# A change to a kernel

A Trainium2 kernel in raw Bass. Each change is traced through the code before it is run; then its result is given, and at the end why.

## The inputs

From the reference program:

~~~python
kernel_name = 'mk_vit_tower_cls_d1_tok_img768_r4_8ad60f'
~~~

The reference program's inputs, by name, type and shape:

~~~text
x: float32 [64, 3, 224, 224]
cls_tok: float32 [1, 1, 192]
L0_tok_W: float32 [192, 768]
L0_tok_b: float32 [192]
L0_attn_W_in: float32 [192, 768]
L0_attn_conv_w: float32 [4, 384, 384]
L0_attn_conv_b: float32 [384]
L0_attn_W_x: float32 [384, 32]
L0_attn_W_dt: float32 [384, 384]
L0_attn_b_dt: float32 [384]
L0_attn_A_log: float32 [384, 16]
L0_attn_D: float32 [384]
L0_attn_W_out: float32 [384, 192]
L0_attn_gamma: float32 [192]
L0_attn_beta: float32 [192]
L0_ffn_switch_w: float32 [192, 8]
L0_ffn_switch_b: float32 [8]
L0_ffn_w1: float32 [8, 192, 768]
L0_ffn_b1: float32 [8, 768]
L0_ffn_w2: float32 [8, 768, 192]
L0_ffn_b2: float32 [8, 192]
~~~

## The kernel

This version passes the check below. Parts that the changes do not touch are left out, as marked.

~~~python
from contextlib import ExitStack
import concourse.bass as bass
from concourse import mybir
F32 = mybir.dt.float32
I32 = mybir.dt.int32
BF16 = mybir.dt.bfloat16
U32 = mybir.dt.uint32
ALU = mybir.AluOpType
ACT = mybir.ActivationFunctionType
AX = mybir.AxisListType
ds = bass.ds
P = 128
IMAGES = 64
PAIRS = IMAGES // 2
PATCHES = 196
L = PATCHES + 1
TOK = IMAGES * L
N2 = 2 * L
H0 = 99
HSTEP = L - H0
DIM = 192
# ... lines 22 to 25 left out
MB = INNER // P
NS = 16
# ... lines 28 to 43 left out
SP = 4
NG = NS // SP
NQ = P // 32
UNITS = MB * NG
# ... lines 48 to 54 stand in the diff
ARENA = 43800
W_HI = FF + FF // 2
W_DOWN = KF * DIM
def need(eng, sem, count):
    if not isinstance(count, int) or count > 0:
        eng.wait_ge(sem, count)
def build(nc, x, cls_tok, tok_w, tok_b, w_inx, w_zlo, w_zhi, conv_w, conv_b, w_x, w_dt, b_dt, a_log, d_skip, w_out, gamma,
          beta, sw_w, sw_b, w_pack, b2, out):
# ... lines 63 to 69 stand in the diff
        def sem(name):
# ... lines 71 to 78 left out
        pick = sb("pick", [P, 2 * NG, P], BF16)
# ... lines 80 to 113 left out
        ob = carve(H0, 4, DIM)
        t_lo = carve(P, 2, L + 3)
        t_hi = carve(P, 2, L + 3)
        xz = [carve(P, 2 * MB, N2) for _ in range(2)]
        spv = carve(P, MB, N2)
# ... lines 119 to 125 stand in the diff
        y = carve(P, MB, N2)
        hb_at = at[0]
        hb = [carve(P, NQ, N2) for _ in range(BUFS)]
# ... lines 129 to 133 left out
        rs1, rs2, rs3 = (carve(H0, 4) for _ in range(3))
        nb1, nb2, nb3 = (carve(H0, 4) for _ in range(3))
# ... lines 136 to 157 left out
        before = carve(H0, H0)
# ... lines 159 to 184 left out
        banks = ctx.enter_context(nc.psum_tensor("banks", [P, 8 * 512], F32))
# ... lines 186 to 207 left out
        s_h = sem("h_ready")
# ... lines 209 to 213 left out
        s_trf_copied = sem("front_transposes_copied")
        s_gmm = sem("front_product_done")
        s_gev = sem("front_product_copied")
        s_x = sem("x_ready")
# ... lines 218 to 222 left out
        s_cb = sem("c_spread")
        s_spa = sem("softplus_abs")
        s_spe = sem("softplus_exp")
        s_spt = sem("softplus_rounded")
        s_spc = sem("softplus_rest")
        s_spl = sem("softplus_ln")
        s_spd = sem("softplus_sum")
# ... lines 230 to 235 left out
        s_cc = sem("c_copied")
        s_pow = [sem(f"deviation_ready{i}") for i in range(3)]
        s_var = [sem(f"variance_ready{i}") for i in range(3)]
        s_ddu = sem("delta_du_stored")
        s_rep = [sem(f"delta_du_spread{m}") for m in range(MB)]
        s_oev = sem("out_product_copied")
        s_dx = sem("skip_product_done")
        s_onorm = sem("out_normalised")
# ... lines 244 to 248 left out
        s_rs2 = sem("rstd2_ready")
# ... lines 250 to 258 left out
        s_trb_copied = sem("back_transposes_copied")
        s_lgmm = sem("logits_product_done")
        s_lg = sem("logits_ready")
# ... lines 262 to 289 left out
        s_put = [sem(f"tile_rows_stored{i}") for i in range(2)]
# ... lines 291 to 299 stand in the diff
            r = g % 2
# ... lines 301 to 305 left out
        def _(sp):
# ... lines 307 to 319 left out
            def load_patches(n):
                need(sp, s_tokmm, 2 * n)
                sp.dma_start(patches[:, :, :, 1:L], x[ds(n, 1)].rearrange("o p k b n -> (o p) k b n")
                             if not isinstance(n, int) else x[n]).then_inc(s_patch, 16)
            def store_rows(n, r):
                sp.wait_ge(s_rows, n + 1)
                t = rows_dram[ds(n * N2, N2), :].rearrange("(b t) d -> t b d", b=2)
                v = rows[r].rearrange("p (b f) d -> p b f d", f=2)
                sp.dma_start(t[0:H0], v[:, :, 0, :]).then_inc(s_stored[r], 16)
                sp.dma_start(t[H0:L], v[1:H0, :, 1, :]).then_inc(s_stored[r], 16)
# ... lines 330 to 367 stand in the diff
            sp.dma_start(slot_id, slot_dram.rearrange("(p c) o -> p (c o)", p=P)).then_inc(s_slot, 16)
            def load_expert(k, g):
# ... lines 370 to 372 left out
                sp.dma_start(wp[g], w_pack[ds(e, 1)].rearrange("o p n -> (o p) n")).then_inc(s_w[g], 16)
                sp.dma_start(b2r[g], b2[ds(e, 1), :].rearrange("o n -> (o n)").partition_broadcast(P)).then_inc(s_w[g], 16)
            sp.wait_ge(s_tex, 1)
# ... lines 376 to 394 left out
        def _(pool):
# ... lines 396 to 401 left out
            def rstd(n, which):
# ... lines 403 to 412 left out
            def times_c(n, r, u):
                pool.wait_ge(s_scan, 2 * (UNITS * n + u + 1))
                pool.wait_ge(s_cc, NG * n + u % NG + 1)
                v = hb[u % BUFS]
# ... lines 417 to 423 stand in the diff
                need(pool, s_stored[r], 16 * (n - r))
                pool.tensor_tensor(rows[r][:, :, 0:DIM], h[r][:, :, :], bet[:, :].unsqueeze(1).to_broadcast([H0, 4, DIM]),
                                   ALU.add).then_inc(s_hbeta, 1)
            def apply_gamma(n):
                pool.wait_ge(s_onorm, n + 1)
                pool.tensor_tensor(ob[:, :, :], ob[:, :, :], gam[:, :].unsqueeze(1).to_broadcast([H0, 4, DIM]),
                                   ALU.mult).then_inc(s_gam, 1)
            def add_residual(n, r):
# ... lines 432 to 494 stand in the diff
            pool.memset(before, 1.0).then_inc(s_pool0, 1)
# ... lines 496 to 559 left out
        def _(act):
# ... lines 561 to 563 left out
            act.activation(neg_a[:, :], neg_a[:, :], ACT.Copy, scale=-1.0).then_inc(s_nega, 1)
            def decays(n, k):
                m, g = k // (2 * NG), k // 2 % NG
                if k % (2 * NG) == 0:
                    act.wait_ge(s_rep[m], REP * (n + 1))
                need(act, s_scan, 2 * UNITS * n + k - 1)
# ... lines 570 to 576 stand in the diff
            def normalise(n, dst, src, rs, nb, s_rs, s_out, cs):
                if cs[0] == 0:
# ... lines 579 to 583 left out
            def front_norm(n, r):
                need(act, s_trf, 2 * n)
                normalise(n, lambda c: hn[:, c, :], lambda c: h[r][:, c, :], rs1, nb1, s_rs1, s_hn, range(4))
            def copy_out(n, o, b):
# ... lines 588 to 597 stand in the diff
                          range(4))
# ... lines 599 to 616 stand in the diff
                        need(act, s_du, n - 1)
                    ins = act.activation(xz[r][:, t, :], src, ACT.Identity, bias=cb[:, t:t + 1])
# ... lines 619 to 634 left out
                ins.then_inc(s_gev, 1)
            def middle_bc(n, r):
# ... lines 637 to 649 stand in the diff
                need(act, s_ddu, DDU * n)
                act.activation(du[:, :, :], spe[:, :, :], ACT.Ln, bias=1.0).then_inc(s_spl, 1)
            def copy_back_t(n, o, b):
# ... lines 653 to 733 stand in the diff
                need(act, s_scat[r], 16 * 8 * ((t - r) // 2) if isinstance(t, int) else 64 * (t - r))
                act.activation(sidx[r], desti[:, ds(t * 8, 8)], ACT.Copy)
                act.activation(sval[r], ids[:, ds(t * 8, 8)], ACT.Copy).then_inc(s_dest[r], 1)
# ... lines 737 to 770 left out
        def _(pe):
# ... lines 772 to 782 left out
            def tok(n, o, b):
# ... lines 784 to 791 left out
            def front_t(n, o, b):
                pe.wait_ge(s_hn, n + 1)
                v = kbank(FT[b], o)
                for f in (1, 0):
                    c = f * HSTEP
# ... lines 797 to 804 stand in the diff
                    pe.matmul(v[:, 0:N2], v_lo[:, k, c], t_lo[:, :, k:k + L], start=(k == 0), stop=False)
# ... lines 806 to 826 stand in the diff
            def spread_b(n, r, u):
                if u == 0:
# ... lines 829 to 837 stand in the diff
                    need(pe, s_yev, MB * n + m)
                    pe.wait_ge(s_x, n + 1)
                    pe.matmul(ps_y[:, 0:N2], skip[:, m, :], xz[r][:, m, :], start=True, stop=False,
                              skip_group_check=True).then_inc(s_dx, 1)
                pe.wait_ge(s_mulp, UNITS * n + u + 1)
                for q in range(NQ):
                    mm = pe.matmul(ps_y[q * 32:(q + 1) * 32, 0:N2], gather_q[:, :], hb[u % BUFS][:, q, :], start=False,
                                   stop=(g == NG - 1), skip_group_check=True)
                mm.then_inc(s_ysum, 1)
# ... lines 847 to 853 stand in the diff
                        mm = pe.matmul(v[0:H0, f * DIM:(f + 1) * DIM], y[:, k, c:c + H0], wout[:, k, :], start=(k == 0),
                                       stop=(k == MB - 1))
# ... lines 856 to 862 stand in the diff
                    mm = pe.transpose(v[0:DLO, (2 + f) * H0:(3 + f) * H0], src[:, P:DIM], ident[0:H0, 0:H0])
                mm.then_inc(s_trb, 1)
            def router(n, o):
                pe.wait_ge(s_trb_copied, 2 * (n + 1))
                for c in range(4):
                    v = kbank(ROUTE, o)[0:H0, c * E:(c + 1) * E]
# ... lines 869 to 1023 stand in the diff
# ... lines 1024 to 1027 left out
            pe.wait_ge(s_lg, PAIRS)
# ... lines 1029 to 1088 left out
        def _(dve):
# ... lines 1090 to 1109 left out
            dve.memset(pick[:, :, :], 0.0).then_inc(s_pick, 1)
# ... lines 1111 to 1118 left out
# ... lines 1119 to 1129 stand in the diff
# ... lines 1130 to 1138 left out
            def front_stats(n, r):
                stats(n, lambda c: h[r][:, c, :], st1, mv1, s_h, 2 * (n + 1), s_rs1, s_st1, s_mv1)
            def bx(n, u):
                m = u // NG
                if u % NG == 0:
# ... lines 1144 to 1150 stand in the diff
                if k % 2 == 0:
                    dve.wait_ge(s_bx, UNITS * n + k // 2 + 1)
                v = hb[k // 2 % BUFS].rearrange("p q t -> p (q t)")[:, k % 2 * 2 * N2:(k % 2 + 1) * 2 * N2]
                dve.tensor_tensor_scan(v, decay[k % 2], v, 0.0, ALU.mult, ALU.add).then_inc(s_scan, 1)
            def last_bc(n, r):
                v = slice(P - 2 * NS, P)
                dve.wait_ge(s_bcmid, n + 1)
                dve.tensor_tensor(bc3[r][v], bcf[v], bc3[r][v], ALU.subtract).then_inc(s_bc3, 1)
            def take_y(n, r, m):
# ... lines 1160 to 1164 left out
            def out_stats(n):
                stats(n, lambda c: ob[:, c, :], st2, mv2, s_oev, 2 * (n + 1), s_rs2, s_st2, s_mv2)
            def row_stats(n, r):
                stats(n, lambda c: rows[r][:, c, 0:DIM], st3, mv3, s_h2, n + 1, s_rs3, s_st3, s_mv3)
            def take_logits(n, o):
                dve.wait_ge(s_lgmm, n + 1)
                dve.tensor_tensor(logits[:, ds(4 * n, 4), :], kbank(ROUTE, o)[0:H0, 0:4 * E].rearrange(
                    "p (c e) -> p c e", c=4), swb[:, :].unsqueeze(1).to_broadcast([H0, 4, E]), ALU.add).then_inc(s_lg, 1)
            def softplus_t(n):
# ... lines 1174 to 1228 stand in the diff
# ... lines 1229 to 1434 left out
~~~

## The check

Each version is built for the chip and then run in the instruction-level simulator with its race detector on. The run must end, and the outputs must be finite and agree with the reference within bounds. A version can fail by a data race, a semaphore race, a deadlock, NaN or inf, wrong values, a read of memory that it has not written, or a refusal by the build. The simulator fills memory that was never written with NaN and refuses most reads of bytes that still belong to an earlier tile.

## Change 1, to the kernel above

~~~diff
--- before.py
+++ after.py
@@ -48,7 +48,7 @@
 BUFS = 6
 LAG = 3
 REP = 16 * SP
-DDU = 16 * MB * NQ
+DDU = 16 * MB
 PIECES = (0, 2, 3)
 POOL0 = 5
 POOL_SET = 8 + 2 * GRING
@@ -63,7 +63,7 @@
     rows_dram = nc.dram_tensor("rows_scratch", (TOK, 2 * DIM), F32, kind="Internal").ap()
     slot_dram = nc.dram_tensor("slot_scratch", (SLOTS, 1), I32, kind="Internal").ap()
     gate_dram = nc.dram_tensor("gate_scratch", (TOK, 2), F32, kind="Internal").ap()
-    ddu_dram = nc.dram_tensor("delta_du_scratch", (2, MB, 32, 2, NQ, N2), F32, kind="Internal").ap()
+    ddu_dram = nc.dram_tensor("delta_du_scratch", (2, MB, NQ, 32, 2 * N2), F32, kind="Internal").ap()
     with ExitStack() as ctx:
         def sb(name, shape, dt=F32):
             return ctx.enter_context(nc.sbuf_tensor(name, shape, dt))
@@ -119,7 +119,7 @@
         spe = carve(P, MB, N2)
         ddu = carve(P, MB, 2, N2)
         delta, du = ddu[:, :, 0, :], ddu[:, :, 1, :]
-        rep = [carve(P, 2, NQ, N2) for _ in range(MB)]
+        rep = [carve(P, NQ, 2, N2) for _ in range(MB)]
         bcf = carve(P, N2)
         c_rep = [carve(P, NG, N2) for _ in range(2)]
         bc3 = [carve(P, L).bitcast(BF16) for _ in range(2)]
@@ -291,9 +291,11 @@
         CLEAR = 5
         CONSTS = 20
         BC, DT, Z = MB, MB + 1, 2 * MB + 1
-        OUT, BT, ROUTE = 3, 20, 22
-        TOKS, FT, CS = (10, 11), (16, 17), (14, 15, 18, 19)
         K_OF = (0, 1, 2, 5, 6, 7, 8, 9, 12, 13)
+        MADE = (1, 2, 3, 4, 5, 6, 7, 8, 9, 10)
+        TAKEN = (1, 2, 3, 4, 5, 6, 7, 8, 9, 10)
+        OUT, TOKS, FT = (3, 4), (10, 11), (16, 17)
+        BT, CS, ROUTE = (20, 21), (14, 15, 18, 19), 22
         def kbank(k, odd):
             return ps_k2[(k + odd) % 2]
         def hidden_part(g, f):
@@ -330,38 +332,37 @@
             def store_ddu(n, r):
                 sp.wait_ge(s_du, n + 1)
                 for m in range(MB):
-                    for q in range(NQ):
-                        sp.dma_start(ddu_dram[r, m, :, :, q, :], ddu[q * 32:(q + 1) * 32, m]).then_inc(s_ddu, 16)
+                    sp.dma_start(ddu_dram[r, m].rearrange("q c x -> (q c) x"),
+                                 ddu[:, m].rearrange("p c t -> p (c t)")).then_inc(s_ddu, 16)
                 sp.wait_ge(s_ddu, DDU * (n + 1))
                 sp.wait_ge(s_clsrow, 16)
             def load_rep(n, r, m):
                 need(sp, s_scan, 2 * UNITS * (n - 1) + 2 * NG * (m + 1))
                 for j in range(SP):
-                    sp.dma_start(rep[m][j * 32:(j + 1) * 32], ddu_dram[r, m]).then_inc(s_rep[m], 16)
-            def body(i, r, front, tok):
-                if tok:
+                    sp.dma_start(rep[m][j * 32:(j + 1) * 32].rearrange("p q c t -> p q (c t)"),
+                                 ddu_dram[r, m].rearrange("q c x -> c q x")).then_inc(s_rep[m], 16)
+            def body(i, r, on):
+                o = 1 - r
+                if 2 in on:
                     load_patches(i + 2)
-                load_rep(i, r, 2)
-                if front:
-                    store_ddu(i + 1, 1 - r)
-                    load_rep(i + 1, 1 - r, 0)
-                    load_rep(i + 1, 1 - r, 1)
-                if not isinstance(i, int) or i >= 1:
-                    store_rows(i - 1, 1 - r)
+                if 0 in on:
+                    load_rep(i, r, 2)
+                if 1 in on:
+                    store_ddu(i + 1, o)
+                if 1 in on:
+                    load_rep(i + 1, o, 0)
+                if 1 in on:
+                    load_rep(i + 1, o, 1)
+                if -1 in on:
+                    store_rows(i - 1, o)
             sp.wait_ge(s_dve0, 1)
-            load_patches(0)
-            load_patches(1)
-            store_ddu(0, 0)
-            load_rep(0, 0, 0)
-            load_rep(0, 0, 1)
-            for i in range(4):
-                body(i, i % 2, True, True)
+            for i in range(-2, 4):
+                body(i, i % 2, range(-i, PAIRS - i))
             with sp.Fori(4, PAIRS - 3, 2) as i:
-                body(i, 0, True, True)
-                body(i + 1, 1, True, True)
-            body(PAIRS - 2, 0, True, False)
-            body(PAIRS - 1, 1, False, False)
-            store_rows(PAIRS - 1, 1)
+                body(i, 0, range(-4, 4))
+                body(i + 1, 1, range(-4, 4))
+            for i in range(PAIRS - 2, PAIRS + 2):
+                body(i, i % 2, range(-i, PAIRS - i))
             for b in range(2):
                 sp.wait_ge(s_scat[b], 16 * COLS // 2)
             sp.wait_ge(s_fill, 16)
@@ -417,7 +418,7 @@
                 pool.tensor_tensor(v[:, :, :], v[:, :, :], c_rep[r][:, u % NG].unsqueeze(1).to_broadcast([P, NQ, N2]),
                                    ALU.mult).then_inc(s_mulp, 1)
             def rest_bc(n, r):
-                pool.wait_ge(s_gev, 10 * n + BC + 1)
+                pool.wait_ge(s_gev, 10 * n + TAKEN[BC])
                 pool.tensor_tensor(bcf, bcf, bc3[r], ALU.subtract).then_inc(s_bcrest, 1)
             def fill_rows(n, r):
                 pool.wait_ge(s_h, 2 * (n + 1))
@@ -432,63 +433,58 @@
                 pool.wait_ge(s_gam, n + 1)
                 pool.wait_ge(s_hbeta, n + 1)
                 pool.tensor_tensor(rows[r][:, :, 0:DIM], rows[r][:, :, 0:DIM], ob[:, :, :], ALU.add).then_inc(s_h2, 1)
-            def softplus_rest(n):
+            def softplus_sum(n):
                 pool.wait_ge(s_spe, n + 1)
                 pool.tensor_tensor(spv[:, :, :], spv[:, :, :], spe[:, :, :], ALU.add).then_inc(s_spd, 1)
+            def softplus_rest(n):
                 pool.wait_ge(s_spd, n + 1)
                 pool.wait_ge(s_spt, n + 1)
                 pool.tensor_tensor(spv[:, :, :], spv[:, :, :], delta[:, :, :], ALU.subtract).then_inc(s_spc, 1)
-            def make_delta(n, r):
+            def make_delta(n):
                 pool.wait_ge(s_spl, n + 1)
                 pool.wait_ge(s_spc, n + 1)
                 pool.tensor_tensor(delta[:, :, :], spv[:, :, :], du[:, :, :], ALU.add).then_inc(s_delta, 1)
+            def make_du(n, r):
+                pool.wait_ge(s_x, n + 1)
                 pool.wait_ge(s_delta, n + 1)
                 pool.tensor_tensor(du[:, :, :], delta[:, :, :], xz[r][:, 0:MB, :], ALU.mult).then_inc(s_du, 1)
-            def body(i, r, front, tokens):
-                back = not isinstance(i, int) or i >= 1
+            def body(i, r, on):
                 o = 1 - r
-                n = i + 1
                 for u in range(UNITS):
-                    if back and u == 5:
+                    if -1 in on and u == 5:
                         rstd(i - 1, 2)
-                    if front and u == 7:
-                        softplus_rest(n)
-                    if tokens and u == 9:
+                    if 1 in on and u == 7:
+                        softplus_sum(i + 1)
+                    if 1 in on and u == 7:
+                        softplus_rest(i + 1)
+                    if 2 in on and u == 9:
                         rstd(i + 2, 1)
-                    if u:
+                    if 0 in on and u > 0:
                         times_c(i, r, u - 1)
-                    elif back:
+                    if -1 in on and u == 0:
                         times_c(i - 1, o, UNITS - 1)
-                    if u == 2:
+                    if 0 in on and u == 2:
                         fill_rows(i, r)
-                    if front and u == 5:
-                        rest_bc(n, o)
-                    if front and u == 7:
-                        make_delta(n, o)
-                    if back and u == 8:
+                    if 1 in on and u == 5:
+                        rest_bc(i + 1, o)
+                    if 1 in on and u == 7:
+                        make_delta(i + 1)
+                    if 1 in on and u == 7:
+                        make_du(i + 1, o)
+                    if -1 in on and u == 8:
                         apply_gamma(i - 1)
+                    if -1 in on and u == 8:
                         add_residual(i - 1, o)
-                    if back and u == 10:
+                    if -1 in on and u == 10:
                         rstd(i - 1, 3)
             pool.wait_ge(s_pool0, POOL0)
-            rstd(0, 1)
-            rstd(1, 1)
-            rest_bc(0, 0)
-            softplus_rest(0)
-            make_delta(0, 0)
-            for i in range(4):
-                body(i, i % 2, True, True)
+            for i in range(-2, 4):
+                body(i, i % 2, range(-i, PAIRS - i))
             with pool.Fori(4, PAIRS - 3, 2) as i:
-                body(i, 0, True, True)
-                body(i + 1, 1, True, True)
-            body(PAIRS - 2, 0, True, False)
-            body(PAIRS - 1, 1, False, False)
-            n = PAIRS - 1
-            times_c(n, 1, UNITS - 1)
-            rstd(n, 2)
-            apply_gamma(n)
-            add_residual(n, 1)
-            rstd(n, 3)
+                body(i, 0, range(-4, 4))
+                body(i + 1, 1, range(-4, 4))
+            for i in range(PAIRS - 2, PAIRS + 2):
+                body(i, i % 2, range(-i, PAIRS - i))
             pool.wait_ge(s_stored[0], 16 * PAIRS)
             pool.wait_ge(s_stored[1], 16 * PAIRS)
             pool.wait_ge(s_lg, PAIRS)
@@ -570,7 +566,7 @@
                 for f in range(2):
                     q = k % 2 * 2 + f
                     c = (m * NG + g) * NQ + q
-                    d = rep[m][:, 0, q, :].rearrange("p (b t) -> p b t", b=2)[:, :, 1:L]
+                    d = rep[m][:, q, 0, :].rearrange("p (b t) -> p b t", b=2)[:, :, 1:L]
                     o = decay[k % 2][:, f * N2:(f + 1) * N2].rearrange("p (b t) -> p b t", b=2)[:, :, 1:L]
                     ins = act.activation(o, d, ACT.Exp, scale=neg_a[:, c:c + 1])
                 ins.then_inc(s_a, 1)
@@ -588,10 +584,10 @@
                 act.wait_ge(s_opmm, 2 * n + b + 1)
                 if b == 0:
                     need(act, s_h2, n)
-                act.activation(ob[:, 2 * b:2 * b + 2, :].rearrange("p f d -> p (f d)"), kbank(OUT + b, o)[0:H0, 0:2 * DIM],
+                act.activation(ob[:, 2 * b:2 * b + 2, :].rearrange("p f d -> p (f d)"), kbank(OUT[b], o)[0:H0, 0:2 * DIM],
                                ACT.Copy).then_inc(s_oev, 1)
-            def out_norm(n, cs):
-                normalise(n, lambda c: ob[:, c, :], lambda c: ob[:, c, :], rs2, nb2, s_rs2, s_onorm, cs)
+            def out_norm(n):
+                normalise(n, lambda c: ob[:, c, :], lambda c: ob[:, c, :], rs2, nb2, s_rs2, s_onorm, range(4))
             def row_norm(n, r):
                 need(act, s_trb, 2 * (n - 1))
                 normalise(n, lambda c: rows[r][:, c, DIM:2 * DIM], lambda c: rows[r][:, c, 0:DIM], rs3, nb3, s_rs3, s_rows,
@@ -599,18 +595,18 @@
             def copy_front_t(n, o, b):
                 act.wait_ge(s_trf, 2 * n + b + 1)
                 if b == 0:
-                    need(act, s_gmm, 10 * n)
+                    need(act, s_gmm, 10 * (n - 1) + max(*MADE[0:MB], *MADE[Z:]))
                 v = kbank(FT[b], o)
                 act.activation(t_lo[:, b, 1:L + 1], v[:, 0:L], ACT.Copy)
                 act.activation(t_hi[0:DLO, b, 1:L + 1], v[0:DLO, L:2 * L], ACT.Copy)
                 act.activation(t_hi[DLO:P, b, 0:L], v[0:DLO, L:2 * L], ACT.Copy).then_inc(s_trf_copied, 1)
-            def copy_c(n, r, g):
+            def copy_c(n, r, o, g):
                 act.wait_ge(s_cb, NG * n + g + 1)
                 need(act, s_mulp, UNITS * (n - 1))
-                act.activation(c_rep[r][:, g], kbank(CS[g], 1 - r)[:, 0:N2], ACT.Copy).then_inc(s_cc, 1)
-            def copy_product(n, r, t):
-                act.wait_ge(s_gmm, 10 * n + t + 1)
-                src = kbank(K_OF[t], 1 - r)[:, 0:N2]
+                act.activation(c_rep[r][:, g], kbank(CS[g], o)[:, 0:N2], ACT.Copy).then_inc(s_cc, 1)
+            def copy_product(n, r, o, t):
+                act.wait_ge(s_gmm, 10 * n + MADE[t])
+                src = kbank(K_OF[t], o)[:, 0:N2]
                 if t < BC:
                     if t == 0:
                         need(act, s_dx, MB * (n - 1))
@@ -637,13 +633,13 @@
                 act.wait_ge(s_bcrest, n + 1)
                 act.activation(bc3[r][DLO:P], bcf[DLO:P], ACT.Copy).then_inc(s_bcmid, 1)
             def silu_x(n, r):
-                act.wait_ge(s_gev, 10 * n + BC)
+                act.wait_ge(s_gev, 10 * n + max(TAKEN[0:MB]))
                 act.activation(xz[r][:, 0:MB, :], xz[r][:, 0:MB, :], ACT.Silu).then_inc(s_x, 1)
             def silu_z(n, r):
-                act.wait_ge(s_gev, 10 * (n + 1))
+                act.wait_ge(s_gev, 10 * n + max(TAKEN[Z:]))
                 act.activation(xz[r][:, MB:2 * MB, :], xz[r][:, MB:2 * MB, :], ACT.Silu).then_inc(s_z, 1)
             def softplus_exp(n):
-                act.wait_ge(s_gev, 10 * n + Z)
+                act.wait_ge(s_gev, 10 * n + max(TAKEN[DT:Z]))
                 act.activation(spe[:, :, :], spe[:, :, :], ACT.Exp, scale=-1.0).then_inc(s_spe, 1)
             def softplus_ln(n):
                 act.wait_ge(s_spe, n + 1)
@@ -653,81 +649,78 @@
                 act.wait_ge(s_trb, 2 * n + b + 1)
                 if b == 0:
                     need(act, s_lgmm, n)
-                v = kbank(BT + b, o)
+                v = kbank(BT[b], o)
                 act.activation(h2_lo[:, 2 * b:2 * b + 2, :], v[:, 0:2 * H0], ACT.Copy)
                 act.activation(h2_hi[0:DLO, 2 * b:2 * b + 2, :], v[0:DLO, 2 * H0:4 * H0], ACT.Copy).then_inc(s_trb_copied, 1)
-            def body(i, r, front, tokens):
-                back = not isinstance(i, int) or i >= 1
+            def body(i, r, on):
                 o = 1 - r
-                n = i + 1
                 for k in range(2 * UNITS):
-                    decays(i, k)
-                    if front:
-                        for t in {3: (0,), 5: (1,), 7: (2,), 10: (BC,), 11: (DT,), 12: (DT + 1,), 13: (DT + 2,),
-                                  14: (Z,), 17: (Z + 1,), 18: (Z + 2,)}.get(k, ()):
-                            copy_product(n, o, t)
-                        if k == 7:
-                            silu_x(n, o)
-                    if k == 7:
+                    if 0 in on:
+                        decays(i, k)
+                    if 1 in on and k == 3:
+                        copy_product(i + 1, o, r, 0)
+                    if 1 in on and k == 5:
+                        copy_product(i + 1, o, r, 1)
+                    if 1 in on and k == 7:
+                        copy_product(i + 1, o, r, 2)
+                    if 1 in on and k == 7:
+                        silu_x(i + 1, o)
+                    if 0 in on and k == 7:
                         silu_z(i, r)
-                    if back and k in (8, 9):
-                        copy_out(i - 1, r, k - 8)
-                    if front and k == 12:
-                        middle_bc(n, o)
-                    if front and k == 14:
-                        softplus_exp(n)
-                    if front and k == 15:
-                        softplus_ln(n)
-                    if back and k == 16:
-                        out_norm(i - 1, range(4))
-                    if tokens and k == 19:
+                    if -1 in on and k == 8:
+                        copy_out(i - 1, r, 0)
+                    if -1 in on and k == 9:
+                        copy_out(i - 1, r, 1)
+                    if 1 in on and k == 10:
+                        copy_product(i + 1, o, r, BC)
+                    if 1 in on and k == 11:
+                        copy_product(i + 1, o, r, DT)
+                    if 1 in on and k == 12:
+                        copy_product(i + 1, o, r, DT + 1)
+                    if 1 in on and k == 12:
+                        middle_bc(i + 1, o)
+                    if 1 in on and k == 13:
+                        copy_product(i + 1, o, r, DT + 2)
+                    if 1 in on and k == 14:
+                        copy_product(i + 1, o, r, Z)
+                    if 1 in on and k == 14:
+                        softplus_exp(i + 1)
+                    if 1 in on and k == 15:
+                        softplus_ln(i + 1)
+                    if -1 in on and k == 16:
+                        out_norm(i - 1)
+                    if 1 in on and k == 17:
+                        copy_product(i + 1, o, r, Z + 1)
+                    if 1 in on and k == 18:
+                        copy_product(i + 1, o, r, Z + 2)
+                    if 2 in on and k == 19:
                         front_norm(i + 2, r)
-                    if front and k == 20:
-                        copy_c(n, o, 0)
-                        copy_c(n, o, 1)
-                    if tokens and k == 21:
+                    if 1 in on and k == 20:
+                        copy_c(i + 1, o, r, 0)
+                    if 1 in on and k == 20:
+                        copy_c(i + 1, o, r, 1)
+                    if 2 in on and k == 21:
                         copy_front_t(i + 2, r, 0)
+                    if 2 in on and k == 21:
                         copy_front_t(i + 2, r, 1)
-                    if back and k == 22:
+                    if -1 in on and k == 22:
                         row_norm(i - 1, o)
-                    if front and k == 23:
-                        copy_c(n, o, 2)
-                        copy_c(n, o, 3)
-                    if back and k == 23:
+                    if 1 in on and k == 23:
+                        copy_c(i + 1, o, r, 2)
+                    if 1 in on and k == 23:
+                        copy_c(i + 1, o, r, 3)
+                    if -1 in on and k == 23:
                         copy_back_t(i - 1, r, 0)
+                    if -1 in on and k == 23:
                         copy_back_t(i - 1, r, 1)
             act.wait_ge(s_dve0, CLEAR)
-            front_norm(0, 0)
-            copy_front_t(0, 0, 0)
-            copy_front_t(0, 0, 1)
-            for t in range(10):
-                if t == BC:
-                    silu_x(0, 0)
-                copy_product(0, 0, t)
-                if t == BC:
-                    middle_bc(0, 0)
-                if t == Z - 1:
-                    softplus_exp(0)
-                    softplus_ln(0)
-            for g in range(NG):
-                copy_c(0, 0, g)
-            front_norm(1, 1)
-            copy_front_t(1, 1, 0)
-            copy_front_t(1, 1, 1)
-            for i in range(4):
-                body(i, i % 2, True, True)
+            for i in range(-2, 4):
+                body(i, i % 2, range(-i, PAIRS - i))
             with act.Fori(4, PAIRS - 3, 2) as i:
-                body(i, 0, True, True)
-                body(i + 1, 1, True, True)
-            body(PAIRS - 2, 0, True, False)
-            body(PAIRS - 1, 1, False, False)
-            n = PAIRS - 1
-            copy_out(n, 0, 0)
-            copy_out(n, 0, 1)
-            out_norm(n, range(4))
-            row_norm(n, 1)
-            copy_back_t(n, 0, 0)
-            copy_back_t(n, 0, 1)
+                body(i, 0, range(-4, 4))
+                body(i + 1, 1, range(-4, 4))
+            for i in range(PAIRS - 2, PAIRS + 2):
+                body(i, i % 2, range(-i, PAIRS - i))
             act.wait_ge(s_exin, 1)
             act.activation(ex, ex, ACT.Exp).then_inc(s_exout, 1)
             def batch(t, r):
@@ -797,8 +790,8 @@
                     pe.transpose(v[:, c:c + H0], hn[:, 2 * b + f, 0:P], ident[0:H0, 0:H0])
                     mm = pe.transpose(v[0:DLO, L + c:L + c + H0], hn[:, 2 * b + f, P:DIM], ident[0:H0, 0:H0])
                 mm.then_inc(s_trf, 1)
-            def conv(n, r, t):
-                v = kbank(K_OF[t], 1 - r)
+            def conv(n, r, o, t):
+                v = kbank(K_OF[t], o)
                 c = slice(t * P, (t + 1) * P)
                 pe.wait_ge(s_trf_copied, 2 * (n + 1))
                 for k in range(TAPS):
@@ -806,21 +799,23 @@
                 for k in range(2):
                     mm = pe.matmul(v[:, 0:N2], v_hi[:, k, c], t_hi[:, :, 2 * k:2 * k + L], start=False, stop=(k == 1))
                 mm.then_inc(s_gmm, 1)
-            def bc(n, r):
-                v = kbank(K_OF[BC], 1 - r)
+            def bc(n, r, o):
+                v = kbank(K_OF[BC], o)
                 pe.wait_ge(s_x, n + 1)
                 for k in range(MB):
                     mm = pe.matmul(v[:, 0:N2], wx[:, k].rearrange("p c n -> p (c n)"), xz[r][:, k, :], start=(k == 0),
                                    stop=(k == MB - 1))
                 mm.then_inc(s_gmm, 1)
-            def dt(n, r, t):
-                v = kbank(K_OF[t], 1 - r)
+            def dt(n, r, o, t):
+                v = kbank(K_OF[t], o)
+                pe.wait_ge(s_x, n + 1)
                 c = slice((t - DT) * P, (t - DT + 1) * P)
                 for k in range(MB):
                     mm = pe.matmul(v[:, 0:N2], wdt[:, k, c], xz[r][:, k, :], start=(k == 0), stop=(k == MB - 1))
                 mm.then_inc(s_gmm, 1)
-            def z(n, r, t):
-                v = kbank(K_OF[t], 1 - r)
+            def z(n, r, o, t):
+                v = kbank(K_OF[t], o)
+                pe.wait_ge(s_trf_copied, 2 * (n + 1))
                 c = slice((t - Z) * P, (t - Z + 1) * P)
                 pe.matmul(v[:, 0:N2], wz_lo[:, c], t_lo[:, :, 1:L + 1], start=True, stop=False)
                 pe.matmul(v[:, 0:N2], wz_hi[:, c], t_hi[:, :, 1:L + 1], start=False, stop=True).then_inc(s_gmm, 1)
@@ -829,9 +824,9 @@
                     pe.wait_ge(s_bc3, n + 1)
                 need(pe, s_bx, UNITS * n + u)
                 pe.matmul(ps_b[:, 0:N2], pick[:, u % NG, :], bc3[r], start=True, stop=True).then_inc(s_bb, 1)
-            def spread_c(n, r, g):
+            def spread_c(n, r, o, g):
                 pe.wait_ge(s_bc3, n + 1)
-                pe.matmul(kbank(CS[g], 1 - r)[:, 0:N2], pick[:, NG + g, :], bc3[r], start=True, stop=True).then_inc(s_cb, 1)
+                pe.matmul(kbank(CS[g], o)[:, 0:N2], pick[:, NG + g, :], bc3[r], start=True, stop=True).then_inc(s_cb, 1)
             def state_sum(n, r, u):
                 m, g = u // NG, u % NG
                 if g == 0:
@@ -847,7 +842,7 @@
             def out_product(n, o, b):
                 if b == 0:
                     pe.wait_ge(s_yev, MB * (n + 1))
-                v = kbank(OUT + b, o)
+                v = kbank(OUT[b], o)
                 for f in range(2):
                     c = b * L + f * HSTEP
                     for k in range(MB):
@@ -856,7 +851,7 @@
                 mm.then_inc(s_opmm, 1)
             def back_t(n, r, o, b):
                 pe.wait_ge(s_rows, n + 1)
-                v = kbank(BT + b, o)
+                v = kbank(BT[b], o)
                 for f in range(2):
                     src = rows[r][:, 2 * b + f, DIM:2 * DIM]
                     pe.transpose(v[:, f * H0:(f + 1) * H0], src[:, 0:P], ident[0:H0, 0:H0])
@@ -869,155 +864,145 @@
                     pe.matmul(v, h2_lo[:, c, :], sww_lo[:, :], start=True, stop=False)
                     mm = pe.matmul(v, h2_hi[:, c, :], sww_hi[:, :], start=False, stop=True)
                 mm.then_inc(s_lgmm, 1)
-            def body(i, r, front, tokens):
-                back = not isinstance(i, int) or i >= 1
+            def body(i, r, on):
                 o = 1 - r
-                n = i + 1
                 for u in range(UNITS):
-                    if u + 1 < UNITS:
+                    if 0 in on and u + 1 < UNITS:
                         spread_b(i, r, u + 1)
-                    elif front:
-                        spread_b(n, o, 0)
-                    if u >= LAG:
+                    if 1 in on and u + 1 == UNITS:
+                        spread_b(i + 1, o, 0)
+                    if 0 in on and u >= LAG:
                         state_sum(i, r, u - LAG)
-                    elif back:
+                    if -1 in on and u < LAG:
                         state_sum(i - 1, o, UNITS + u - LAG)
-                    if front and u == 0:
-                        need(pe, s_cc, NG * (i + 1))
-                        need(pe, s_trb_copied, 2 * (i - 1))
-                        conv(n, o, 0)
-                    if front and u == 1:
-                        need(pe, s_lg, i - 1)
-                        conv(n, o, 1)
-                    if front and u == 2:
-                        pe.wait_ge(s_gev, 10 * n + 1)
-                        conv(n, o, 2)
-                    if back and u == 3:
-                        if front:
-                            pe.wait_ge(s_gev, 10 * n + 2)
+                    if 1 in on and u == 0:
+                        if -2 in on:
+                            pe.wait_ge(s_trb_copied, 2 * (i - 2) + 2)
+                        elif 0 in on:
+                            pe.wait_ge(s_cc, NG * i + 4)
                         else:
-                            pe.wait_ge(s_cc, NG * n)
-                            pe.wait_ge(s_lg, i - 1)
+                            pe.wait_ge(s_trf_copied, 2 * (i + 1) + 2)
+                        conv(i + 1, o, r, 0)
+                    if 1 in on and u == 1:
+                        if -2 in on:
+                            pe.wait_ge(s_lg, i - 2 + 1)
+                        elif 0 in on:
+                            pe.wait_ge(s_cc, NG * i + 3)
+                        else:
+                            pe.wait_ge(s_trf_copied, 2 * (i + 1) + 1)
+                        conv(i + 1, o, r, 1)
+                    if 1 in on and u == 2:
+                        pe.wait_ge(s_gev, 10 * (i + 1) + 1)
+                        conv(i + 1, o, r, 2)
+                    if -1 in on and u == 3:
+                        if 1 in on:
+                            pe.wait_ge(s_gev, 10 * (i + 1) + 2)
+                        else:
+                            pe.wait_ge(s_lg, i - 2 + 1)
                         out_product(i - 1, r, 0)
-                        if front:
-                            pe.wait_ge(s_gev, 10 * n + 3)
+                    if -1 in on and u == 3:
+                        if 1 in on:
+                            pe.wait_ge(s_gev, 10 * (i + 1) + 3)
+                        else:
+                            pe.wait_ge(s_trb_copied, 2 * (i - 2) + 2)
                         out_product(i - 1, r, 1)
-                    if front and u == 4:
-                        need(pe, s_oev, 2 * i - 1)
-                        bc(n, o)
-                        need(pe, s_oev, 2 * i)
-                        dt(n, o, DT)
-                    if front and u == 5:
-                        pe.wait_ge(s_gev, 10 * n + BC + 1)
-                        dt(n, o, DT + 1)
-                        pe.wait_ge(s_gev, 10 * n + DT + 1)
-                        dt(n, o, DT + 2)
-                    if front and u == 6:
-                        pe.wait_ge(s_gev, 10 * n + DT + 2)
-                        z(n, o, Z)
-                    if tokens and u == 6:
-                        pe.wait_ge(s_gev, 10 * n + DT + 3)
+                    if 1 in on and u == 4:
+                        if -1 in on:
+                            pe.wait_ge(s_oev, 2 * (i - 1) + 1)
+                        else:
+                            pe.wait_ge(s_gev, 10 * (i + 1) + 2)
+                        bc(i + 1, o, r)
+                    if 1 in on and u == 4:
+                        if -1 in on:
+                            pe.wait_ge(s_oev, 2 * (i - 1) + 2)
+                        else:
+                            pe.wait_ge(s_gev, 10 * (i + 1) + 3)
+                        dt(i + 1, o, r, DT)
+                    if 1 in on and u == 5:
+                        pe.wait_ge(s_gev, 10 * (i + 1) + 4)
+                        dt(i + 1, o, r, DT + 1)
+                    if 1 in on and u == 5:
+                        pe.wait_ge(s_gev, 10 * (i + 1) + 5)
+                        dt(i + 1, o, r, DT + 2)
+                    if 1 in on and u == 6:
+                        pe.wait_ge(s_gev, 10 * (i + 1) + 6)
+                        z(i + 1, o, r, Z)
+                    if 2 in on and u == 6:
+                        if 1 in on:
+                            pe.wait_ge(s_gev, 10 * (i + 1) + 7)
                         tok(i + 2, r, 0)
-                    if tokens and u == 7:
-                        pe.wait_ge(s_gev, 10 * n + Z + 1)
+                    if 2 in on and u == 7:
+                        if 1 in on:
+                            pe.wait_ge(s_gev, 10 * (i + 1) + 8)
                         tok(i + 2, r, 1)
-                    if front and u == 8:
-                        if tokens:
+                    if 1 in on and u == 8:
+                        if 2 in on:
                             pe.wait_ge(s_h, 2 * (i + 2) + 1)
                         else:
-                            pe.wait_ge(s_gev, 10 * n + DT + 3)
-                        z(n, o, Z + 1)
-                        if tokens:
-                            pe.wait_ge(s_h, 2 * (i + 3))
+                            pe.wait_ge(s_gev, 10 * (i + 1) + 7)
+                        z(i + 1, o, r, Z + 1)
+                    if 1 in on and u == 8:
+                        if 2 in on:
+                            pe.wait_ge(s_h, 2 * (i + 2) + 2)
                         else:
-                            pe.wait_ge(s_gev, 10 * n + Z + 1)
-                        z(n, o, Z + 2)
-                    if front and u == 9:
-                        pe.wait_ge(s_gev, 10 * n + Z + 2)
-                        spread_c(n, o, 0)
-                        pe.wait_ge(s_gev, 10 * n + Z + 3)
-                        spread_c(n, o, 1)
-                    if tokens and u == 10:
-                        pe.wait_ge(s_cc, NG * n + 1)
+                            pe.wait_ge(s_gev, 10 * (i + 1) + 8)
+                        z(i + 1, o, r, Z + 2)
+                    if 1 in on and u == 9:
+                        pe.wait_ge(s_gev, 10 * (i + 1) + 9)
+                        spread_c(i + 1, o, r, 0)
+                    if 1 in on and u == 9:
+                        pe.wait_ge(s_gev, 10 * (i + 1) + 10)
+                        spread_c(i + 1, o, r, 1)
+                    if 2 in on and u == 10:
+                        if 1 in on:
+                            pe.wait_ge(s_cc, NG * (i + 1) + 1)
+                        else:
+                            pe.wait_ge(s_h, 2 * (i + 2) + 1)
                         front_t(i + 2, r, 0)
-                        pe.wait_ge(s_cc, NG * n + 2)
+                    if 2 in on and u == 10:
+                        if 1 in on:
+                            pe.wait_ge(s_cc, NG * (i + 1) + 2)
+                        else:
+                            pe.wait_ge(s_h, 2 * (i + 2) + 2)
                         front_t(i + 2, r, 1)
-                    if front and u == 11:
-                        if tokens:
+                    if 1 in on and u == 11:
+                        if 2 in on:
                             pe.wait_ge(s_trf_copied, 2 * (i + 2) + 1)
                         else:
-                            pe.wait_ge(s_cc, NG * n + 1)
-                        spread_c(n, o, 2)
-                        if tokens:
-                            pe.wait_ge(s_trf_copied, 2 * (i + 3))
+                            pe.wait_ge(s_cc, NG * (i + 1) + 1)
+                        spread_c(i + 1, o, r, 2)
+                    if 1 in on and u == 11:
+                        if 2 in on:
+                            pe.wait_ge(s_trf_copied, 2 * (i + 2) + 2)
                         else:
-                            pe.wait_ge(s_cc, NG * n + 2)
-                        spread_c(n, o, 3)
-                    if back and u == 11:
-                        if front:
-                            pe.wait_ge(s_cc, NG * n + 3)
+                            pe.wait_ge(s_cc, NG * (i + 1) + 2)
+                        spread_c(i + 1, o, r, 3)
+                    if -1 in on and u == 11:
+                        if 1 in on:
+                            pe.wait_ge(s_cc, NG * (i + 1) + 3)
                         else:
-                            pe.wait_ge(s_oev, 2 * i)
+                            pe.wait_ge(s_oev, 2 * (i - 1) + 2)
                         back_t(i - 1, o, r, 0)
-                        if front:
-                            pe.wait_ge(s_cc, NG * n + 4)
+                    if -1 in on and u == 11:
+                        if 1 in on:
+                            pe.wait_ge(s_cc, NG * (i + 1) + 4)
+                        else:
+                            pe.wait_ge(s_oev, 2 * (i - 1) + 1)
                         back_t(i - 1, o, r, 1)
+                    if -1 in on and u == 11:
+                        pe.wait_ge(s_trb_copied, 2 * (i - 1) + 1)
                         router(i - 1, r)
             pe.wait_ge(s_const, 16 * CONSTS)
             pe.wait_ge(s_pool0, POOL0)
             pe.wait_ge(s_dve0, CLEAR)
             pe.wait_ge(s_vcopy, VPROD)
-            tok(0, 0, 0)
-            tok(0, 0, 1)
-            pe.wait_ge(s_h, 2)
-            tok(1, 1, 0)
-            tok(1, 1, 1)
-            pe.wait_ge(s_h, 4)
-            front_t(0, 0, 0)
-            front_t(0, 0, 1)
-            conv(0, 0, 0)
-            conv(0, 0, 1)
-            pe.wait_ge(s_gev, 1)
-            conv(0, 0, 2)
-            bc(0, 0)
-            dt(0, 0, DT)
-            pe.wait_ge(s_gev, BC + 1)
-            dt(0, 0, DT + 1)
-            pe.wait_ge(s_gev, DT + 1)
-            dt(0, 0, DT + 2)
-            pe.wait_ge(s_gev, DT + 2)
-            z(0, 0, Z)
-            pe.wait_ge(s_gev, Z + 1)
-            z(0, 0, Z + 1)
-            z(0, 0, Z + 2)
-            pe.wait_ge(s_gev, Z + 2)
-            spread_c(0, 0, 0)
-            pe.wait_ge(s_gev, Z + 3)
-            spread_c(0, 0, 1)
-            pe.wait_ge(s_cc, 2)
-            spread_c(0, 0, 2)
-            spread_c(0, 0, 3)
-            pe.wait_ge(s_cc, 4)
-            front_t(1, 1, 0)
-            front_t(1, 1, 1)
-            spread_b(0, 0, 0)
-            for i in range(4):
-                body(i, i % 2, True, True)
+            for i in range(-2, 4):
+                body(i, i % 2, range(-i, PAIRS - i))
             with pe.Fori(4, PAIRS - 3, 2) as i:
-                body(i, 0, True, True)
-                body(i + 1, 1, True, True)
-            body(PAIRS - 2, 0, True, False)
-            body(PAIRS - 1, 1, False, False)
-            n = PAIRS - 1
-            for u in range(UNITS - LAG, UNITS):
-                state_sum(n, 1, u)
-            pe.wait_ge(s_lg, n)
-            out_product(n, 0, 0)
-            out_product(n, 0, 1)
-            pe.wait_ge(s_oev, 2 * PAIRS)
-            back_t(n, 1, 0, 0)
-            back_t(n, 1, 0, 1)
-            router(n, 0)
+                body(i, 0, range(-4, 4))
+                body(i + 1, 1, range(-4, 4))
+            for i in range(PAIRS - 2, PAIRS + 2):
+                body(i, i % 2, range(-i, PAIRS - i))
             def rank(src):
                 for half in range(2):
                     v = src.rearrange("p e c -> p (e c)")[:, half * 512:(half + 1) * 512]
@@ -1119,11 +1104,11 @@
             for m in range(MB):
                 ins = dve.tensor_scalar(skip[:, m, :], ident[:, :], dsk[:, m:m + 1], None, ALU.mult)
             ins.then_inc(s_dve0, 1)
-            def embed(n, r, b):
+            def embed(n, r, o, b):
                 if b == 0:
                     need(dve, s_hbeta, n - 1)
                 dve.wait_ge(s_tokmm, 2 * n + b + 1)
-                dve.tensor_tensor(h[r][:, 2 * b:2 * b + 2, :], kbank(TOKS[b], r)[0:H0, 0:2 * DIM].rearrange(
+                dve.tensor_tensor(h[r][:, 2 * b:2 * b + 2, :], kbank(TOKS[b], o)[0:H0, 0:2 * DIM].rearrange(
                     "p (f d) -> p f d", f=2), tok_bias[:, :, :], ALU.add).then_inc(s_h, 1)
             def stats(n, src, st, mv, s_in, count, s_rs, s_st, s_mv):
                 need(dve, s_rs, n)
@@ -1144,7 +1129,7 @@
                     dve.wait_ge(s_rep[m], REP * (n + 1))
                 dve.wait_ge(s_bb, UNITS * n + u + 1)
                 need(dve, s_ysum, UNITS * n + u - BUFS + 1)
-                dve.tensor_tensor(hb[u % BUFS][:, :, :], rep[m][:, 1],
+                dve.tensor_tensor(hb[u % BUFS][:, :, :], rep[m][:, :, 1, :],
                                   ps_b[:, 0:N2].unsqueeze(1).to_broadcast([P, NQ, N2]), ALU.mult).then_inc(s_bx, 1)
             def scan(n, k):
                 dve.wait_ge(s_a, 2 * UNITS * n + k + 1)
@@ -1174,55 +1159,42 @@
                 dve.wait_ge(s_spe, n + 1)
                 need(dve, s_ddu, DDU * n)
                 dve.tensor_scalar(delta[:, :, :], spe[:, :, :], 1.0, -1.0, ALU.add, ALU.add).then_inc(s_spt, 1)
-            def body(i, r, front, tokens):
-                back = not isinstance(i, int) or i >= 1
+            def body(i, r, on):
                 o = 1 - r
                 for k in range(2 * UNITS):
-                    if k % 2 == 0:
-                        bx(i, k // 2)
-                    scan(i, k)
-                    if k == 0 and (not isinstance(i, int) or i >= 2):
+                    if 0 in on:
+                        if k % 2 == 0:
+                            bx(i, k // 2)
+                        scan(i, k)
+                    if -2 in on and k == 0:
                         take_logits(i - 2, o)
-                    if back:
-                        if k == 5:
-                            take_y(i - 1, o, 2)
-                        if k == 9:
-                            out_stats(i - 1)
-                        if k == 19:
-                            row_stats(i - 1, o)
-                    if k in (13, 21):
-                        take_y(i, r, (k - 13) // 8)
-                    if front:
-                        if k == 13:
-                            last_bc(i + 1, o)
-                        if k == 14:
-                            softplus_t(i + 1)
-                    if tokens:
-                        if k in (15, 16):
-                            embed(i + 2, r, k - 15)
-                        if k == 17:
-                            front_stats(i + 2, r)
-            embed(0, 0, 0)
-            embed(0, 0, 1)
-            front_stats(0, 0)
-            embed(1, 1, 0)
-            embed(1, 1, 1)
-            front_stats(1, 1)
-            last_bc(0, 0)
-            softplus_t(0)
-            for i in range(4):
-                body(i, i % 2, True, True)
+                    if -1 in on and k == 5:
+                        take_y(i - 1, o, 2)
+                    if -1 in on and k == 9:
+                        out_stats(i - 1)
+                    if 0 in on and k == 13:
+                        take_y(i, r, 0)
+                    if 1 in on and k == 13:
+                        last_bc(i + 1, o)
+                    if 1 in on and k == 14:
+                        softplus_t(i + 1)
+                    if 2 in on and k == 15:
+                        embed(i + 2, r, r, 0)
+                    if 2 in on and k == 16:
+                        embed(i + 2, r, r, 1)
+                    if 2 in on and k == 17:
+                        front_stats(i + 2, r)
+                    if -1 in on and k == 19:
+                        row_stats(i - 1, o)
+                    if 0 in on and k == 21:
+                        take_y(i, r, 1)
+            for i in range(-2, 4):
+                body(i, i % 2, range(-i, PAIRS - i))
             with dve.Fori(4, PAIRS - 3, 2) as i:
-                body(i, 0, True, True)
-                body(i + 1, 1, True, True)
-            body(PAIRS - 2, 0, True, False)
-            body(PAIRS - 1, 1, False, False)
-            n = PAIRS - 1
-            take_logits(n - 1, 1)
-            take_y(n, 1, 2)
-            out_stats(n)
-            row_stats(n, 1)
-            take_logits(n, 0)
+                body(i, 0, range(-4, 4))
+                body(i + 1, 1, range(-4, 4))
+            for i in range(PAIRS - 2, PAIRS + 2):
+                body(i, i % 2, range(-i, PAIRS - i))
             steps = [0]
             def link(ins):
                 steps[0] += 1
~~~

### Trace

1. Hunks in order.
- `DDU`: 16·MB·NQ becomes 16·MB. `ddu_dram`: (2, MB, 32, 2, NQ, N2) becomes (2, MB, NQ, 32, 2·N2). `rep`: [P, 2, NQ, N2] becomes [P, NQ, 2, N2].
- Constants: `MADE`, `TAKEN`, and `OUT`, `BT` as tuples.
- SP: `store_ddu` uses 3 DMAs, `load_rep` is regrouped, `body` takes a range `on`, and loops run from -2 to PAIRS+1.
- Pool: softplus and delta helpers are split, `make_du` waits on `s_x`, new `body`.
- ACT: `rep` index, `OUT[b]`, `BT[b]`, explicit bank parity `o`, waits rewritten with `MADE`/`TAKEN`, new `body`.
- PE: parity argument, waits added in `dt` and `z`, bank waits rewritten, prologue and epilogue removed.
- DVE: `embed` parity, `rep[m][:, :, 1, :]`, new `body`.

2. Layout. `ddu[:, m]` is [128, 2, 394], flattened to 788 per partition. It goes to DRAM row q·32+c. `load_rep` writes `rep[j*32+c, q, :]` from `[q, c, :]`, so partition j·32+c gets source partition q·32+c, delta first and du second. The old code put the same values at [.., 0, q] and [.., 1, q]. `decays` reads `rep[m][:, q, 0, :]` and `bx` reads `rep[m][:, :, 1, :]`, shape [P, 4, 394]. Dim 0 steps one partition on both SBUF sides, and the last dim is contiguous. Values match.

3. Counts. MB = 384/128 = 3, so `store_ddu` adds 48 and `DDU` = 48. SP waits for `DDU * (n + 1)` before any `load_rep`. The Trainium skill's DMA page says two DMAs on one queue are not ordered and that the full completion count is the fence; this wait is the full count. ACT and DVE use the same `DDU * n`. `REP` = 64 with four DMAs of 16, unchanged.

4. Does a slot of `ddu_dram` get overwritten while read? `store_ddu(i+2)` waits `s_du` i+3; `make_du(i+2)` sits in body i+1 at u=7, after `times_c(i+1, .., 6)` with that body's scans, which follow all scans of i and therefore `s_rep[2]` of i. Closed by that chain.

5. Ranges. i=-2 gives {2..}; i=-1 gives {1, 2..}; i=0 gives {0, 1, 2..}; i=1 adds -1; i=2 adds -2. Fori covers 4..29 with -2..2 all on. i=30 lacks 2; i=31 has -2, -1, 0; i=32 has -2, -1; i=33 has -2. Each stage therefore runs for n=0..31 once. Parity: `-1 % 2` is 1, so body(-1) has r=1, o=0 and processes pair 0 with index 0. Correct. In body 33, `take_logits(31, 0)` meets `router(31, 0)` of body 32.

6. Bank waits, bank = (k + r) % 2. Body -2: tok uses banks 0 and 1; `front_t` (k 16, 17) waits `s_h` 1 and 2, which release those banks. Body -1 (r=1): conv0 on bank 1, last used by `front_t` b=1, waits `s_trf_copied` 2. conv1 on bank 0 waits 1, and `conv` itself waits 2. conv2 on bank 1 waits `s_gev` 1. bc (k5, bank 0) follows conv1 and waits gev 2; dt (k6, bank 1) follows conv2 and waits gev 3. k7 waits 4, k8 waits 5, k9 waits 6, tok k10 waits 7, k11 waits 8, z k12 and k13 wait `s_h` 3 and 4, spreads wait gev 9 and 10. `front_t` waits cc 1 and 2, last spreads wait trf_copied 3 and 4. Each is the reader of the use before it on that bank.

7. Body 0 (r=0): conv0 on bank 0; body -1 used bank 0 last at k19 (19+1 even), cc 4. conv1 waits cc 3 for k18. bc waits gev 12 and dt gev 13. Body 1: conv0 bank 1, last k19 of body 0, cc 8; conv1 cc 7. out_product k3 waits gev 22, k4 waits gev 23; bc and dt wait `s_oev` 1 and 2. back_t k20, k21 wait cc 11 and 12; router k22 waits trb_copied 1, then 2 inside.

8. Body 2 and the loop: conv0 bank 0 follows k21 of body 1, wait trb_copied 2·(i-2)+2 = 2. conv1 bank 1 follows the router, wait `s_lg` 1. For i=28 the same forms give 54 and 27, matching pair 26. Was the dropped `s_cc` wait needed? PE already waited `s_cc` NG·(i)+4 before `back_t` b=1 in the body before, so it is subsumed.

9. Tail. Body 30, no tok: z k12 bank 0 follows k8 (gev +7), k13 follows k9 (+8), k18 follows k14 (cc +1), k19 follows k15 (cc +2). Body 31 (r=1): out k3 bank 0 follows router k22 of body 30, `s_lg` 30; k4 bank 1 follows k21, trb_copied 60. back_t k20 bank 1 follows k4, `s_oev` 62; k21 bank 0 follows k3, `s_oev` 61. Body 32: `s_lg` 31 comes from `take_logits(30)` in the same body, k=0; trb_copied 62; back_t waits `s_oev` 64 and 63. All match.

10. Deadlock in body -1, where the prologue order changed? PE stops at bc for `s_x` 1; ACT gives it at k=7. Pool `rest_bc` needs gev 4, ACT k=10 gives it; `middle_bc` k=12 follows; DVE `last_bc` k=13. ACT k=14 copies Z (gmm 8 needs gev 6), then exp. DVE `softplus_t`, `embed(1)` follow and free PE's z8. Pool u=7 waits `s_spl` from ACT k=15, then u=9 `rstd(1, 1)` feeds `front_norm(1)` at k=19. PE `front_t(1)` needs cc 1 and 2 from k=20. `spread_c` 2 needs trf_copied 3 from k=21, and `copy_c` 2, 3 come at k=23. No cycle. SP's `load_patches(1)` needs tokmm 2 from body -2; `load_patches(2)` needs 4, from body -1 before anything that SP still owes.

11. `copy_front_t` waits gmm 10·(n-1)+10 = 10n, as before; n=0 gives 0, skipped. `silu_x` gets 10n+3, `softplus_exp` 10n+7, `silu_z` 10n+10, `rest_bc` 10n+4: equal to the old numbers. `make_delta` then `make_du` on Pool keep the `s_delta` wait.

12. Negative counts. `load_rep(0, 0, m)` computes -24+8(m+1), at most 0, through `need`. `embed(0)` computes -1 through `need`. Direct waits at i=-2 and -1 are all at least 1. No negative direct wait occurs.

13. Operands and space. Buffer sizes are unchanged, and the strided `rep` reads on DVE and ACT are plain free-dim steps. Setup buffers that may alias the arena stand in omitted lines; the prologue starts behind the same `s_pool0`, `s_dve0` and `s_vcopy` waits.

14. Weighing. No fault was found. The riskiest new accesses are the bank reuses in the partial bodies, especially body 31's `out_product`, closed by `pe.wait_ge(s_lg, i - 2 + 1)` and the `s_trb_copied` wait. The version is expected to pass.

Verdict before the run: it passes the check (chance of passing: 92 in 100).

### Result

The version passed the check.

## Why change 1 passed

A near version failed with a data race:

~~~text
PsumBankConflict: PSUM bank conflict (core 0): DVE READ(banks) and the earlier PE WRITE(banks) both use PSUM bank 6, partitions 0-31, and nothing orders them: the earlier instruction is PE instruction #426 and engine DVE is only synchronized with PE instructions through #415.
Prior Instruction I-3940 :  PE Matmult out=[dt.float32@banks_set+3072:[[4096, 128], [1, 394]]] in=[dt.float32@arena_set+5838:[[43800, 128], [200, 2], [1, 197]], dt.float32@v_hi_set+384:[[768, 128], [1, 128]]] start_tensor_calc=False stop_tensor_calc=True tile_size=(128, 128) tile_position=(0, 0)  update:S[front_product_done]++1
[cut]
~~~

From that version to this one:

~~~diff
--- before.py
+++ after.py
@@ -1105,9 +1105,9 @@
                 ins = dve.tensor_scalar(skip[:, m, :], ident[:, :], dsk[:, m:m + 1], None, ALU.mult)
             ins.then_inc(s_dve0, 1)
-            def embed(n, r, b):
+            def embed(n, r, o, b):
                 if b == 0:
                     need(dve, s_hbeta, n - 1)
                 dve.wait_ge(s_tokmm, 2 * n + b + 1)
-                dve.tensor_tensor(h[r][:, 2 * b:2 * b + 2, :], kbank(TOKS[b], r)[0:H0, 0:2 * DIM].rearrange(
+                dve.tensor_tensor(h[r][:, 2 * b:2 * b + 2, :], kbank(TOKS[b], o)[0:H0, 0:2 * DIM].rearrange(
                     "p (f d) -> p f d", f=2), tok_bias[:, :, :], ALU.add).then_inc(s_h, 1)
             def stats(n, src, st, mv, s_in, count, s_rs, s_st, s_mv):
@@ -1168,5 +1168,5 @@
                         scan(i, k)
                     if -2 in on and k == 0:
-                        take_logits(i - 2, r)
+                        take_logits(i - 2, o)
                     if -1 in on and k == 5:
                         take_y(i - 1, o, 2)
@@ -1180,7 +1180,7 @@
                         softplus_t(i + 1)
                     if 2 in on and k == 15:
-                        embed(i + 2, r, 0)
+                        embed(i + 2, r, r, 0)
                     if 2 in on and k == 16:
-                        embed(i + 2, r, 1)
+                        embed(i + 2, r, r, 1)
                     if 2 in on and k == 17:
                         front_stats(i + 2, r)
~~~

The DVE read of router output could most easily have broken. Body `i` on PE calls `router(i - 1, r)`. DVE reads that result one body later, when the parity has flipped, so `take_logits(i - 2, o)` is right. Body 1 writes `kbank(22, 1)`, and body 2 has r=0, o=1 and reads `kbank(22, 1)`.

The near version had `take_logits(i - 2, r)`. In body 2 that reads `kbank(22, 0)`, the bank where `conv(i + 1, o, r, 0)` writes. Conv 0 waits for `s_trb_copied`, not for the logits, and DVE waits only for `s_lgmm`, so nothing orders the two.

The message fits. The PE write starts at element 3072 = 6·512, bank 6. Its weights are `v_hi` at +384, the second k of conv t=0, and it increments `front_product_done`. The DVE instruction is not named, but is likely `take_logits`. The `embed` edits are inert, since both calls pass r for `o`.

The rule is in the message and in the Trainium skill's PSUM page: two engines on one bank and quadrant must be ordered. With `o`, the read shares its bank with conv 1, which `pe.wait_ge(s_lg, i - 2 + 1)` holds back.

On a chip. No chip run of this version is shown, and a pass in the simulator leaves that open.

The trace in hindsight. The forecast was right. Step 5 decided the critical parity with "`take_logits(31, 0)` meets `router(31, 0)` of body 32": body 33 has r=1, o=0, and body 32 has r=0. It tests only the tail; the same formula gives parity 1 on both sides in body 2. Step 8 adds the `s_lg` wait that protects that bank. Step 14 ranks the partial bodies' PE reuse highest and does not single out the DVE reader's parity.

Step 3's 384 rests on left-out lines, though the printed `v_hi` offset agrees with it; step 13 leaves setup aliasing open. The pass settles, for the simulator, the doubts about start order and tail waits.

To carry over. When a software pipeline with alternating PSUM banks is rewritten with explicit parities, compute writer and reader bank for each stage whose consumer runs in a later body. Then check that the bank's next writer waits on that consumer.
